# A change to a kernel

A Trainium2 kernel in raw Bass. Each change is traced through the code before it is run; then its result is given, and at the end why.

## The inputs

From the reference program:

~~~python
kernel_name = 'mk_vit_tower_d2_tok_img768_r4_90d567'
~~~

The reference program's inputs, by name, type and shape:

~~~text
x: float32 [64, 3, 224, 224]
L0_tok_W: float32 [192, 768]
L0_tok_b: float32 [192]
L0_tok_class_token: float32 [1, 192]
L0_tok_pos_embed: float32 [197, 192]
L0_attn_proj_w: float32 [192, 192]
L0_attn_proj_b: float32 [192]
L0_ffn_w_fc: float32 [768, 192]
L0_ffn_b_fc: float32 [768]
L0_ffn_w_proj: float32 [192, 768]
L0_ffn_b_proj: float32 [192]
L0_ffn_alpha_e: float32 [3]
L0_ffn_alpha_r: float32 [3]
L1_attn_W_qkv: float32 [192, 2304]
L1_attn_W_0: float32 [768, 192]
L1_ffn_w1: float32 [768, 192]
L1_ffn_b1: float32 [768]
L1_ffn_alpha_w1: float32 [768]
L1_ffn_alpha_a1: float32 [192]
L1_ffn_w2: float32 [192, 768]
L1_ffn_b2: float32 [192]
L1_ffn_alpha_w2: float32 [192]
L1_ffn_alpha_a2: float32 [768]
~~~

## The kernel

This version passes the check below. Parts that the changes do not touch are left out, as marked.

~~~python
from contextlib import ExitStack
import numpy as np
import concourse.bass as bass
from concourse import mybir
F32 = mybir.dt.float32
F16 = mybir.dt.float16
BF16 = mybir.dt.bfloat16
I32 = mybir.dt.int32
ALU = mybir.AluOpType
ACT = mybir.ActivationFunctionType
AX = mybir.AxisListType
P = 128
D = 192
KH = 96
LO = D - P
PATCH_K = 6
SEQ = 197
TAIL = SEQ - P
ROWS = (P, TAIL)
COLS = (slice(0, P), slice(P, SEQ))
# ... lines 21 to 25 left out
NQ = 64
NK = SEQ - NQ
NK1 = P - NQ
# ... lines 29 to 33 left out
PARTS = ((0, 0), (0, 1), (1, 0))
FIRST = P - TAIL
REST = TAIL - FIRST
# ... lines 37 to 42 stand in the diff
        def sb(name, shape, dt=F32):
            return ctx.enter_context(nc.sbuf_tensor(name, shape, dt))
        S = {
            "h": sb("h", [P, n_img, 2, D]),
            "stats": sb("stats", [P, n_img * 2, 6]),
            "mean": sb("mean", [P, n_img * 2]),
            "moments": sb("moments", [P, n_img * 2, 2]),
            "shift": sb("shift", [P, n_img * 2]),
            "growth": sb("growth", [P, n_img * 2]),
            "rstd": sb("rstd", [P, n_img * 2]),
            "ident": sb("ident", [P, P]),
            "ident16": sb("ident16", [P, P], F16),
            "ident_b": sb("ident_b", [P, P], BF16),
            "pw": sb("pw", [P, 2, 3, D], F16),
            "pb": sb("pb", [P, D]),
# ... lines 58 to 61 left out
            "wqkv": sb("wqkv", [P, 2, 2, 3 * HID], F16),
            "wo": sb("wo", [P, 2, HC, D], F16),
# ... lines 64 to 99 left out
def stage_tools(nc, ctx):
    def sb(name, shape, dt=F32):
        return ctx.enter_context(nc.sbuf_tensor(name, shape, dt))
    def ps(name, shape, dt=F32):
        return ctx.enter_context(nc.psum_tensor(name, shape, dt))
    def sem(name):
        return ctx.enter_context(nc.semaphore(name))
    return sb, ps, sem
def ahead(s):
    return s.count("'") - s.count("^")
def later(value):
    return not (isinstance(value, int) and value <= 0)
def rounds(eng, order, count, step, after=None, first=1):
    after = after or {}
    shifts = [ahead(s) for s in order]
    tails = [k - ahead(s) for s in order for k in after.get(s.strip("'^"), {})]
    def round_of(i, like):
        for s in order:
            if 0 <= like + ahead(s) < count:
                step(s.strip("'^"), i + ahead(s), like + ahead(s))
            if isinstance(i, int):
                extra = after.get(s.strip("'^"), {}).get(i + ahead(s))
                if extra:
                    extra()
    start = max([first - min(shifts)] + [k + 1 for k in tails])
    turns = (count - max(shifts) - start) // 2
    turns = turns if turns >= 2 else 0
    for i in range(-max(shifts), start):
        round_of(i, i)
    if turns:
        with eng.Fori(0, turns) as u:
            for k in range(2):
                round_of(2 * u + start + k, start + k)
    for i in range(start + 2 * turns, count - min(shifts)):
        round_of(i, i)
def embed_attend(nc, A, S, n_img):
    h, RAW_FROM, RAW_SIZE = S["h"], 50, 13 * 2 * D
    count = n_img // 2
    SP = SEQ + 1
    SCALE = float(16) ** -0.5
    LAST_NORM = 15
    PIECES = PATCH_K // 2
# ... lines 142 to 148 stand in the diff
        sb, ps, sem = stage_tools(nc, ctx)
        if n_img * 2 * D >= RAW_FROM * 2 * D + RAW_SIZE:
            flat = h[:].rearrange("p i c d -> p (i c d)")
            free, front = flat[:, RAW_FROM * 2 * D:], flat[:, 10 * 2 * D:RAW_FROM * 2 * D]
        else:
            free, front = sb("raw_weights", [P, RAW_SIZE])[:], sb("raw_tokens", [P, 4 * 2 * D])[:]
# ... lines 155 to 166 left out
        a_a1 = raw(P, D)
        a_a2 = raw(P, HID)
        c1b = raw(P, D)
# ... lines 170 to 175 stand in the diff
        below = sb("below", [P, 2, 3])
        EDGES = sorted({r * e for r in RATIO_CHOICES for e in EMBED_CHOICES})
        SPANS = [slice(lo, hi) for lo, hi in zip([0] + EDGES, EDGES)]
# ... lines 179 to 184 left out
        moments, growth, shift = S["moments"], S["growth"], S["shift"]
        ones = sb("ones", [P, P], F16)
        pb_high = sb("pb_high", [P, D], F16)
# ... lines 188 to 195 stand in the diff
        pr = [sb(f"pr{b}", [P, NK]) for b in range(2)]
        prs = [sb(f"prs{b}", [P, 2, NK], F16) for b in range(2)]
        pt = [sb(f"pt{b}", [P, 2, 2 * P], F16) for b in range(2)]
        o = [sb(f"o{b}", [P, 3, 2, NQ], F16) for b in range(2)]
# ... lines 200 to 205 left out
        tokens = [ps(f"tokens{m}", [P, 512]) for m in range(2)]
        bank_x = [ps(f"bank_x{part}", [KH, 2, 2, 256], F16) for part in range(2)]
        bank_s = ps("bank_s", [P, 512])
        bank_p = ps("bank_p", [P, 2, 512], F16)
        bank_o = ps("bank_o", [P, 512])
        bank_r = ps("bank_r", [P, 512])
        (tok_loaded, masks_loaded, quantised_loaded, step, tok_hi, early_hi, tok_split, pb_split, masked, weights_hi,
# ... lines 213 to 218 stand in the diff
        root_step_done = sem("a_root_step_done")
        (constants, aggregated, xn_made, xn_hi, xn_split, turned_x, xt_taken, scored, max_found, max_made, exp_made, sum_inverted, pr_hi, pr_split,
         turned_p, pt_done, mixed, o_hi, o_split, projected, h_done) = map(sem, (
             "a_constants", "a_aggregated", "a_xn_made", "a_xn_hi", "a_xn_split", "a_turned_x", "a_xt_taken", "a_scored", "a_max_found", "a_max_made",
             "a_exp_made", "a_sum_inverted", "a_pr_hi", "a_pr_split", "a_turned_p", "a_pt_done", "a_mixed", "a_o_hi", "a_o_split",
             "a_projected", "a_h_done"))
# ... lines 225 to 230 stand in the diff
        def own(m):
            return slice(m * NQ, (m + 1) * NQ)
        with nc.Block() as block:
            @block.sync
            def _(sp):
                def load(s, p, like):
                    b = like % 2
# ... lines 238 to 244 stand in the diff
                def load_quantised():
                    for dst, src in quantised_loads:
# ... lines 247 to 253 stand in the diff
                    last = nc.gpsimd.memset(patches[q][:, :, 0:1], 0.0)
                last.then_inc(zeroed, 1)
                g = nc.gpsimd
                for tile, value in ((zero, 0.0), (eps, EPS), (minus_half, -0.5), (three_halves, 1.5), (unit, 1.0)):
                    last = g.memset(tile[:], value)
                last.then_inc(constants, 1)
                pool.wait_ge(constants, 1)
                def job(s, p, like):
                    b, kind = like % 2, s[0]
                    if kind == "l":
# ... lines 264 to 271 stand in the diff
                        return
                    moment = lambda k: mv[:, :, :, k].rearrange("p b j -> p (b j)")
                    both = bass.ds(4 * (p - 1), 8)
                    if n == 1:
                        pool.wait_ge(aggregated, p + 1)
                        last = g.tensor_tensor(var[:], moment(1), eps[:], ALU.add)
# ... lines 278 to 304 left out
            def _(act):
                def copy(dst, src):
                    return nc.scalar.activation(dst, src, ACT.Copy)
                def high_fc(k):
                    def make():
                        act.wait_ge(masked, 1)
                        for n, span in enumerate(SPANS):
                            last = nc.scalar.activation(S["fc"][:, 0, k, span], r_fc[:, k, span], ACT.Copy, scale=coef[:, k, n:n + 1])
                        last.then_inc(weights_hi, 1)
                    return make
                def high_fp():
                    act.wait_ge(masked, 2)
                    copy(S["fp"][:, 0], r_fp[:]).then_inc(weights_hi, 1)
                def job(s, p, like):
                    b, kind = like % 2, s[0]
# ... lines 320 to 328 stand in the diff
                            act.wait_ge(xn_split, p - 1)
                        for m in range(2):
                            for c in range(2):
# ... lines 332 to 335 left out
                    elif kind == "x":
                        act.wait_ge(xn_made, p + 1)
                        if later(p - 1):
# ... lines 339 to 349 left out
                    elif kind == "e":
# ... lines 351 to 357 left out
                        if later(p - 1):
                            act.wait_ge(turned_p, p - 1)
                        copy(prs[b][:, 0, :], pr[b][:]).then_inc(pr_hi, 1)
                    elif kind == "g":
                        act.wait_ge(mixed, p + 1)
                        act.wait_ge(sum_inverted, p + 1)
                        if later(p - 1):
                            act.wait_ge(projected, p - 1)
                        for m in range(2):
                            last = nc.scalar.activation(o[b][own(m), :, m], bank_o[own(m), 0:D].rearrange("p (r j) -> p j r", j=3), ACT.Copy,
                                                        scale=rinv[b][own(m), 0:1])
# ... lines 369 to 374 stand in the diff
                act.wait_ge(zeroed, 1)
                rounds(act, ACT_ORDER, count, job, {"h1": {3: high_fc(0), 4: high_fc(1), 6: high_fp}}, first=2)
            @block.tensor
            def _(pe):
                t = nc.tensor
                spare = tokens[0][:, 0:2 * D].rearrange("p (k d) -> p k d", k=2)
                last_steps = {("t", 4): 12, ("s", 3): 14, ("t", 3): 10, ("s", 2): 5, ("t", 2): 10, ("s", 1): 5, ("t", 1): 10, ("j", 1): 10}
                def work(n):
                    keep_working(t, n, spare, tok_w[:, 0, 0, 0:P], tok_w[:, 0, 0:2, :])
                def job(s, p, like):
                    b, kind = like % 2, s[0]
                    if isinstance(p, int) and (kind, count - p) in last_steps:
                        pe.wait_ge(taken[0], count)
                        work(last_steps[kind, count - p])
                    if kind == "E":
                        m = int(s[1])
# ... lines 391 to 408 stand in the diff
                        if later(p):
                            pe.wait_ge(xt_taken, p)
                        else:
                            pe.wait_ge(early_hi, 1)
                        for part in range(2):
                            for m in range(2):
                                for c in range(2):
                                    for k in range(2):
                                        last = t.transpose(bank_x[part][:, k, m, COLS[c]], xs[b][0:ROWS[c], part, m, c, k * KH:(k + 1) * KH],
# ... lines 418 to 450 left out
                    elif kind == "j":
                        pe.wait_ge(o_split, p + 1)
                        if later(p):
                            pe.wait_ge(h_done, p)
                        else:
                            pe.wait_ge(pb_split, 1)
                        t.matmul(bank_r[:, 0:D], ones[:], pb_two[:], start=True, stop=False)
                        for j in range(3):
                            for part in range(2):
                                last = t.matmul(bank_r[:, 0:D], o[b][:, j].rearrange("p m r -> p (m r)"), S["pw"][:, part, j, :],
# ... lines 461 to 466 stand in the diff
            def _(dve):
                done = [0]
                v = nc.vector
                def then(ins):
                    done[0] += 1
                    ins.then_inc(step, 1)
                    dve.wait_ge(step, done[0])
                def coefficients():
                    dve.wait_ge(masks_loaded, 16 * len(mask_loads))
                    for j, r in enumerate(RATIO_CHOICES):
                        for i, e in enumerate(EMBED_CHOICES):
# ... lines 478 to 492 left out
                    last.then_inc(masked, 1)
# ... lines 494 to 511 left out
                def mask_fp():
# ... lines 513 to 516 left out
                    last.then_inc(masked, 1)
# ... lines 518 to 523 left out
                def low_fc(k):
                    def make():
                        dve.wait_ge(weights_hi, k + 1)
# ... lines 527 to 531 left out
                def low_fp():
                    dve.wait_ge(weights_hi, 3)
                    then(v.tensor_tensor(S["fp"][:, 1], r_fp[:], S["fp"][:, 0], ALU.subtract))
                def means():
                    dve.wait_ge(quantised_loaded, 16 * len(quantised_loads))
# ... lines 537 to 539 left out
                    then(v.reduce_sum(m2[:], a_a2[:], AX.X))
                    then(v.tensor_scalar(m2[:], m2[:], 1.0 / HID, None, ALU.mult))
                    then(v.reciprocal(S["inv_a2"][:], m2[:]))
                def job(s, p, like):
# ... lines 544 to 555 stand in the diff
                        last.then_inc(counted[n], 1)
                    elif kind == "r":
                        for m in range(2):
                            dve.wait_ge(counted[m], p + 1)
                        if later(p - b):
# ... lines 561 to 580 left out
                    elif kind == "p":
                        dve.wait_ge(pr_hi, p + 1)
                        v.tensor_tensor(prs[b][:, 1, :], pr[b][:], prs[b][:, 0, :], ALU.subtract).then_inc(pr_split, 1)
# ... lines 584 to 600 left out
                    elif kind == "s":
                        dve.wait_ge(h_done, p + 1)
                        v.memset(gate[:, 3:4], 0.0)
                        for m in range(2):
                            v.bn_stats(S["stats"][0:NQ, 2 * (2 * p + m), :], h[0:NQ, 2 * p + m, 0, :])
# ... lines 606 to 608 left out
                v.memset(ones[:], 1.0)
                v.memset(part[:], 0.0)
                v.memset(c1b[:], 0.0)
# ... lines 612 to 617 stand in the diff
                then(v.tensor_copy(pb_high[:], S["pb"][:]))
                then(v.tensor_tensor(pb_rest[:], S["pb"][:], pb_high[:], ALU.subtract))
                then(v.tensor_scalar(pb_row[:], pb_high[:], S["ident"][:, 0:1], None, ALU.mult))
                v.scalar_tensor_tensor(out=pb_two[:], in0=pb_rest[:], scalar=S["ident"][:, 1:2], in1=pb_row[:], op0=ALU.mult, op1=ALU.add)\
# ... lines 622 to 627 stand in the diff
def norm_tables(nc, sb, sem, S, tag, keys=False):
    n = S["mean"].shape[1]
    tmp = [sb(f"{tag}_tmp{k}", [P, n])[:] for k in range(3)] if keys else [S["shift"][:], S["growth"][:], S["moments"][:, :, 0]]
    step, root_ready = sem(f"{tag}_step"), sem(f"{tag}_root_ready")
# ... lines 632 to 635 left out
    def vector(dve):
        done = [0]
        def then(ins):
            done[0] += 1
            ins.then_inc(step, 1)
            dve.wait_ge(step, done[0])
# ... lines 642 to 645 left out
        then(v.scalar_tensor_tensor(out=tmp[0], in0=tmp[0], scalar=half / 2, in1=tmp[0], op0=ALU.mult, op1=ALU.mult))
# ... lines 647 to 663 left out
    def scalar(act):
        act.wait_ge(step, VARIANCE)
# ... lines 666 to 674 left out
    end = turns - (1 + deepest) // 2
# ... lines 676 to 684 left out
def mlp_0(nc, A, S, n_img):
    h, hl, mean, rstd = S["h"], left_tokens(S), S["mean"], S["rstd"]
    count = n_img // 2
# ... lines 688 to 691 left out
    DVE_ORDER = "n' w0 w1 w2 w3 w4 w5 x' f^".split()
    with ExitStack() as ctx:
        sb, ps, sem = stage_tools(nc, ctx)
# ... lines 695 to 698 left out
        free = sb("m_raw_weights", [P, 2 * 3 * HID])
# ... lines 700 to 711 left out
        (keys_added, xn_made, turned, xt_hi, xt_split, fc_made, gelu_made, hid_hi, hid_split, made_y, bias_added, h_done) = map(sem, (
            "m_keys_added", "m_xn_made", "m_turned", "m_xt_hi", "m_xt_split", "m_fc_made", "m_gelu_made", "m_hid_hi", "m_hid_split", "m_made_y",
            "m_bias_added", "m_h_done"))
        (quantised_loaded, qkv_loaded, wo_loaded, step, keys_scaled, weights_hi, quantised_done, qkv_done) = map(sem, (
            "m_quantised_loaded", "m_qkv_loaded", "m_wo_loaded", "m_step", "m_keys_scaled", "m_weights_hi", "m_quantised_done", "m_qkv_done"))
        norm_v, norm_s = norm_tables(nc, sb, sem, S, "n1", keys=True)
        quantised_loads = [(r_w1, A["w1"]), (a_w1, A["alpha_w1_rows"]), (a_w1c, A["alpha_w1_cols"]), (r_w2, A["w2"]), (a_w2, A["alpha_w2"])]
        with nc.Block() as block:
            @block.sync
            def _(sp):
                for dst, src in quantised_loads:
                    sp.dma_start(dst, src).then_inc(quantised_loaded, 16)
                for p in range(count):
                    if p == 16:
                        sp.wait_ge(quantised_done, 1)
                        for k in range(2):
                            sp.dma_start(r_qkv[:, k], A["wqkv"][:, k]).then_inc(qkv_loaded, 16)
                    if p == 22:
                        sp.wait_ge(qkv_done, 1)
                        sp.dma_start(r_wo, A["wo"]).then_inc(wo_loaded, 16)
                    m, row = divmod(p, LEFT_PAIRS)
                    sp.wait_ge(h_done, p + 1)
                    sp.dma_start(h[TAIL:P, 2 * p, 1, :], h[0:FIRST, 2 * p + 1, 1, :]).then_inc(S["moved"], 16)
                    sp.dma_start(hl[row * REST:(row + 1) * REST, m, :], h[FIRST:TAIL, 2 * p + 1, 1, :]).then_inc(S["moved"], 16)
            @block.vector
            def _(dve):
                v = nc.vector
                done = [0]
                def then(ins):
                    done[0] += 1
                    ins.then_inc(step, 1)
                    dve.wait_ge(step, done[0])
                def scales():
                    dve.wait_ge(quantised_loaded, 16 * len(quantised_loads))
# ... lines 746 to 788 left out
                def low_wo():
                    dve.wait_ge(weights_hi, 5)
                    then(v.tensor_tensor(S["wo"][:, 1], r_wo[:], S["wo"][:, 0], ALU.subtract))
                def low_qkv(n):
                    k, part = n // 2, slice((n % 2) * QKV_PART, (n % 2 + 1) * QKV_PART)
                    def make():
                        dve.wait_ge(weights_hi, 1 + n)
                        then(v.tensor_tensor(S["wqkv"][:, 1, k, part], r_qkv[:, k, part], S["wqkv"][:, 0, k, part], ALU.subtract))
# ... lines 797 to 799 left out
                def job(s, p, like):
# ... lines 801 to 809 left out
                    elif kind == "x":
                        dve.wait_ge(xt_hi, p + 1)
                        v.tensor_tensor(xt[b][:, 2, :], bank_x[0][:, 0:PAIR], xt[b][:, 0, :], ALU.subtract)
                        v.tensor_tensor(xt[b][LO:P, 1, :], bank_x[1][LO:P, 0:PAIR], xt[b][LO:P, 1, :], ALU.subtract).then_inc(xt_split, 1)
                    elif kind == "w":
                        f = int(s[1])
                        dve.wait_ge(hid_hi, HC * p + f + 1)
                        v.tensor_tensor(hid[b][:, 1, f, :], act_out[(2 * b + f) % 4][:], hid[b][:, 0, f, :], ALU.subtract).then_inc(hid_split, 1)
# ... lines 818 to 846 left out
            def _(act):
                def copy(dst, src):
                    return nc.scalar.activation(dst, src, ACT.Copy)
# ... lines 850 to 855 left out
                def high_qkv(n):
                    k, part = n // 2, slice((n % 2) * QKV_PART, (n % 2 + 1) * QKV_PART)
                    def make():
                        act.wait_ge(keys_scaled, k + 1)
                        copy(S["wqkv"][:, 0, k, part], r_qkv[:, k, part]).then_inc(weights_hi, 1)
                    return make
                def high_wo():
                    act.wait_ge(wo_loaded, 16)
                    copy(S["wo"][:, 0], r_wo).then_inc(weights_hi, 1)
                def job(s, p, like):
# ... lines 866 to 884 left out
                    else:
                        f = int(s[1])
                        act.wait_ge(gelu_made, HC * p + f + 1)
                        copy(hid[b][:, 0, f, :], act_out[(2 * b + f) % 4][:]).then_inc(hid_hi, 1)
# ... lines 889 to 891 left out
            def _(pe):
# ... lines 893 to 895 left out
                def job(s, p, like):
                    b = like % 2
                    if s == "T":
# ... lines 899 to 903 left out
                        for m in range(2):
                            for c in range(2):
                                lo, x = m * SEQ + c * P, xn[b][0:ROWS[c], m, c, :]
# ... lines 907 to 921 left out
                    else:
# ... lines 923 to 925 left out
                        for m in range(2):
                            for c in range(2):
                                lo = m * SEQ + c * P
# ... lines 929 to 935 left out
def attention_1(nc, S, n_img):
# ... lines 937 to 939 left out
    FLIP_ROWS = (P, TAIL + 11)
# ... lines 941 to 945 left out
    DVE_ORDER = ("m5^ v2 n' r4^ w^^ r5^ q5 m0 v3 x' l4^ r0 m1 q0' o0^ q1' m2 r1 q2' "
                 "m3 q3' o1^ v0' r2 m4 r3 v1' q4' o2^").split()
    POOL_ORDER = ("p3^ p4^ l3^ p5^ k^^ p0 l5^ l0 p1 p2 l1 l2").split()
    JOBS = [s for s in PE_ORDER if s[0] in "xqvw"]
# ... lines 950 to 956 left out
    def job_before(s, i):
        at = JOBS.index(s) - 2
        for back in range(3):
# ... lines 960 to 965 left out
    def later(value):
        return not (isinstance(value, int) and value <= 0)
    with ExitStack() as ctx:
        sb, ps, sem = stage_tools(nc, ctx)
# ... lines 970 to 989 left out
        flipped = [sem(f"b_flipped{r}") for r in range(3)]
        low_by_v, low_by_p = sem("b_low_by_v"), sem("b_low_by_p")
        ready = sem("b_ready")
        max_made = [sem(f"b_max_made{c}") for c in range(2)]
        freed = [sem(f"b_freed{c}") for c in range(2)]
        (xn_made, xt_hi, xt_split, qk_hi, qk_split, v_hi, v_split, inverted, prob_made,
         high_made, mixed, ot_hi, ot_split, filled, cleared, x_ready, q_ready, v_ready, w_ready, h_updated) = map(sem, (
# ... lines 997 to 1002 left out
        left_taken, left_gathered, left_ready, left_added = map(sem, (
            "b_left_taken", "b_left_gathered", "b_left_ready", "b_left_added"))
        norm_v, norm_s = norm_tables(nc, sb, sem, S, "n2")
        def own(odd):
            return slice(odd * SEQ, (odd + 1) * SEQ)
        def at(c, odd):
# ... lines 1009 to 1017 left out
        def made(s, img):
# ... lines 1019 to 1023 left out
        def run(eng, order, step):
# ... lines 1025 to 1029 left out
            first, end = max(2, 1 - min(shifts)), n_img - max(shifts)
# ... lines 1031 to 1041 left out
        with nc.Block() as block:
            @block.tensor
            def _(pe):
# ... lines 1045 to 1055 left out
                def step(s, kind, n, img, like, odd):
# ... lines 1057 to 1072 left out
                    if kind == "x":
                        pe.wait_ge(xn_made, img + 1)
                        for c in range(2):
                            x, one, lo = xn[0:ROWS[c], c, :], S["ident"][0:ROWS[c], 0:ROWS[c]], at(c, odd)
# ... lines 1077 to 1104 left out
                    elif kind == "m":
# ... lines 1106 to 1110 left out
                        b, lo = (odd + n // 2) % 2, (n % 2) * SEQ
# ... lines 1112 to 1138 left out
            def _(act):
                norm_s(act)
                def copy(dst, src):
                    return nc.scalar.activation(dst, src, ACT.Copy)
                def step(s, kind, n, img, like, odd):
# ... lines 1144 to 1146 left out
                    if kind == "x":
# ... lines 1148 to 1150 left out
                        copy(xt[:, 0:2], banks[:, k, 0:2 * SEQ].rearrange("p (h t) -> p h t", h=2)).then_inc(xt_hi, 1)
# ... lines 1152 to 1156 left out
                    elif kind == "v":
# ... lines 1158 to 1160 left out
                        copy(val[odd][0:ROWS[c], 0, c, col:col + VH], banks[0:ROWS[c], k, 0:VH]).then_inc(v_hi, 1)
# ... lines 1162 to 1177 left out
                    elif kind == "h":
# ... lines 1179 to 1181 left out
                        copy(halves[n % 3][:, :, 0, :, 0:SEQ], pr[n % 3][:]).then_inc(high_made, 1)
                    elif kind == "o":
# ... lines 1184 to 1188 left out
                        copy(ot[:, 0, 2 * n:2 * n + 2, own(odd)], bank_o[:, (odd + n) % 2, 0:2 * SEQ].rearrange("p (f t) -> p f t", f=2)).then_inc(ot_hi, 1)
# ... lines 1190 to 1197 left out
            def _(dve):
# ... lines 1199 to 1206 left out
                def step(s, kind, n, img, like, odd):
# ... lines 1208 to 1219 left out
                    elif kind == "q":
                        dve.wait_ge(qk_hi, PAIRS * img + n + 1)
                        v.scalar_tensor_tensor(out=qk[:, n, 1], in0=banks[:, k, 0:2 * SEQ].rearrange("p (g t) -> p g t", g=2), scalar=QK_SCALE,
                                               in1=qk[:, n, 0], op0=ALU.mult, op1=ALU.subtract).then_inc(qk_split, 1)
# ... lines 1224 to 1243 left out
                    elif kind == "o":
                        dve.wait_ge(ot_hi, 3 * img + n + 1)
                        low(ot[:, 1, 2 * n:2 * n + 2, own(odd)], bank_o[:, (odd + n) % 2, 0:2 * SEQ].rearrange("p (f t) -> p f t", f=2),
                            ot[:, 0, 2 * n:2 * n + 2, own(odd)]).then_inc(ot_split, 1)
                    elif kind == "w":
# ... lines 1249 to 1253 left out
                        dve.wait_ge(*made(s, img))
# ... lines 1255 to 1261 left out
                def add_left(m, y):
                    x = hl[0:rows_left[m], m, :]
                    dve.wait_ge(left_ready, m + 1)
                    v.tensor_tensor(x, y[0:rows_left[m]], x, ALU.add).then_inc(left_added, 1)
# ... lines 1266 to 1270 left out
            def _(sp):
                def step(n, img, odd):
                    for c in range(2):
                        sp.wait_ge(*low_made(img, n, c))
                        if later(PAIRS * img + n - 3):
                            sp.wait_ge(mixed, PAIRS * img + n - 3)
                        at, rows = c * P, FLIP_ROWS[c]
# ... lines 1278 to 1283 left out
            def _(pool):
# ... lines 1285 to 1292 left out
                def step(s, kind, n, img, like, odd):
                    if kind == "l":
                        pool.wait_ge(high_made, PAIRS * img + n + 1)
                        for c in range(2):
                            nc.gpsimd.tensor_tensor(halves[n % 3][0:ROWS[c], c, 1, :, 0:SEQ], pr[n % 3][0:ROWS[c], c],
                                                    halves[n % 3][0:ROWS[c], c, 0, :, 0:SEQ], ALU.subtract).then_inc(low_by_p, 1)
# ... lines 1299 to 1314 left out
def mlp_1(nc, S, out, n_img):
# ... lines 1316 to 1323 left out
    count = len(groups)
    def rows(tile):
        return rows_left[tile[1]] if tile[0] == "left" else P
    def column(tile):
        return 4 * tile[1] + 3 if tile[0] == "left" else 4 * tile[0] + tile[1]
    def tokens(tile):
# ... lines 1330 to 1347 left out
    with ExitStack() as ctx:
        sb, ps, sem = stage_tools(nc, ctx)
# ... lines 1350 to 1359 left out
        stored = [sem(f"z_stored{b}") for b in range(2)]
        (xn_made, quantised, turned, xt_done, fc_made, gelu_made, clipped, done_by_s, done_by_p, made_y, scaled, h_done, scaled_rstd) = map(sem, (
            "z_xn_made", "z_quantised", "z_turned", "z_xt_done", "z_fc_made", "z_gelu_made", "z_clipped", "z_done_by_s", "z_done_by_p",
            "z_made_y", "z_scaled", "z_h_done", "z_scaled_rstd"))
        norm_v, norm_s = norm_tables(nc, sb, sem, S, "n3")
# ... lines 1365 to 1377 left out
        with nc.Block() as block:
# ... lines 1379 to 1418 left out
            def _(pool):
                slots = h[:].rearrange("p i c d -> p (i c) d")
                def add_stream(g):
                    b = g % 2
                    pool.wait_ge(scaled, g + 1)
                    for lo, hi, r in halves(g):
                        x, at = res[b][0:r, lo:hi, :], [column(tile) for tile in groups[g][lo:hi]]
# ... lines 1426 to 1431 left out
                def round_chunk(f):
                    def make(g):
# ... lines 1434 to 1437 left out
                        nc.gpsimd.tensor_scalar(hid[g % 2][:, f, 0:n], act_out[(HC * g + f) % 4][:, 0:n], S["inv_a2"][:, 0:1],
                                                ROUND + float(LOW_BITS), ALU.mult, ALU.add).then_inc(done_by_p, 1)
# ... lines 1440 to 1442 left out
            def _(sp):
                def store(g):
                    b = g % 2
                    sp.wait_ge(h_done, g + 1)
                    for k, tile in enumerate(groups[g]):
                        for i, lo, hi, row in pieces(tile):
                            if g == count - 1 and k % 2:
                                continue
                            sp.dma_start(out[i, lo:hi, :], res[b][row:row + hi - lo, k, :]).then_inc(stored[b], 16)
                in_turn([(store, 0)])
                for g in (count - 2, count - 1):
                    sp.wait_ge(stored[g % 2], stores(g))
            @block.scalar
            def _(act):
# ... lines 1457 to 1481 left out
                act.wait_ge(h_done, count)
                for k in (1, 3):
                    for i, lo, hi, row in pieces(groups[last][k]):
                        act.dma_start(out[i, lo:hi, :], res[last % 2][row:row + hi - lo, k, :]).then_inc(stored[last % 2], 16)
            @block.tensor
            def _(pe):
# ... lines 1488 to 1490 left out
                def turn_x(g):
# ... lines 1492 to 1496 left out
                    for k in range(2):
                        for m, tile in enumerate(groups[g]):
                            lo, r = starts(g)[m], rows(tile)
# ... lines 1500 to 1513 left out
                def down(g):
# ... lines 1515 to 1518 left out
                    for m, tile in enumerate(groups[g]):
                        lo, r = starts(g)[m], rows(tile)
# ... lines 1521 to 1527 left out
def laid_out(inp):
    import numpy as np
    f = {k: np.asarray(v) for k, v in inp.items()}
    x = f["x"]
    n = x.shape[0]
    npat = 14
    def halves(a):
        return a.reshape(2, KH, -1).transpose(1, 0, 2)
    def stacks(a):
        return np.stack([a[0:P], np.concatenate([a[P:D], a[P:D]])], axis=1)
    def chunks(a):
        return a.reshape(HC, P, -1).transpose(1, 0, 2)
    def rows(a, m=P):
# ... lines 1541 to 1550 stand in the diff
        "proj_w": f["L0_attn_proj_w"].T.reshape(3, NQ, D).transpose(1, 0, 2),
        "proj_b": rows(f["L0_attn_proj_b"]),
        "fc": stacks(f["L0_ffn_w_fc"].T),
        "fc_b": f["L0_ffn_b_fc"].reshape(HC, P).T,
# ... lines 1555 to 1559 left out
        "identity": np.eye(P, dtype=np.float32),
        "wqkv": stacks(np.concatenate([qk, qkv[:, 2].reshape(D, HID)], axis=1)),
# ... lines 1562 to 1572 left out
def kernel(**inputs):
# ... lines 1574 to 1577 left out
    arrays, A = {}, {}
    for name, a in laid_out(inputs).items():
        a = np.ascontiguousarray(a)
        arrays[f"in_{name}"] = a
        A[name] = nc.dram_tensor(f"in_{name}", a.shape, mybir.dt.from_np(a.dtype), kind="ExternalInput").ap()
# ... lines 1583 to 1587 left out
~~~

## The check

Each version is built for the chip and then run in the instruction-level simulator with its race detector on. The run must end, and the outputs must be finite and agree with the reference within bounds. A version can fail by a data race, a semaphore race, a deadlock, NaN or inf, wrong values, a read of memory that it has not written, or a refusal by the build. The simulator fills memory that was never written with NaN and refuses most reads of bytes that still belong to an earlier tile.

## Change 1, to the kernel above

~~~diff
--- before.py
+++ after.py
@@ -37,6 +37,9 @@
 LEFT_PAIRS = P // REST
 EMBED_CHOICES = (96, 144, 192)
 RATIO_CHOICES = (2, 3, 4)
+LATE = SEQ - P - NQ
+MAIN = SEQ - LATE
+LATE_IMAGES = P // LATE
 def build(nc, A, out):
     n_img = A["x"].shape[0]
     with ExitStack() as ctx:
@@ -142,7 +145,7 @@
     ROOT_GUESS = 1597463007.0
     PE_ORDER = ("E1 t^^^^ x^^^ j^^^^^ m^^^^ E0' s^^^").split()
     ACT_ORDER = ("h1 n^^^ k^^^^ x^^^ h0' e^^^^ g^^^^^").split()
-    DVE_ORDER = ("b1^ r^ i^^^^^ s^^^^^^^ f^^^^^^ m^^^^ x^^^ a0 p^^^^ b0 o^^^^^ t^^^^ a1").split()
+    DVE_ORDER = ("b0^ b1^ r^ i^^^^^ s^^^^^^^ f^^^^^^ m^^^^ x^^^ a0 p^^^^ o^^^^^ t^^^^ a1").split()
     POOL_ORDER = ("l00 l01 l02 l10 l11 q1^ q2^ q3^ q4^ q5^ l12 q6^ q7^ q8^ q9^ q10^ "
                  "q11^ q12^ q13^ q14^ q15^").split()
     with ExitStack() as ctx:
@@ -170,6 +173,16 @@
         r_pw = raw(P, 3, D)
         r_tok = front[:, 0:PATCH_K * D].rearrange("p (k d) -> p k d", k=PATCH_K)
         cls_b = front[:, PATCH_K * D:(PATCH_K + 2) * D].rearrange("p (c d) -> p c d", c=2)
+        late = n_img * LATE
+        late_tiles = [LATE * len(range(k, min(k + LATE_IMAGES, n_img))) for k in range(0, n_img, LATE_IMAGES)]
+        assert len(late_tiles) <= 4
+        at = (PATCH_K + 2) * D
+        r_late = front[:, at:at + PATCH_K * late].rearrange("p (k t) -> p k t", k=PATCH_K)
+        at += PATCH_K * late
+        late_parts = front[:, at:at + PATCH_K * late].bitcast(F16).rearrange("p (a k t) -> p a k t", a=2, k=PATCH_K)
+        at += PATCH_K * late
+        late_pos, late_cls = (front[0:LATE * LATE_IMAGES, at + k * D:at + (k + 1) * D] for k in range(2))
+        late_res = S["wo"][:].rearrange("p a f d -> p (a f d)")[:, 0:2 * D * len(late_tiles)].bitcast(F32).rearrange("p (n d) -> p n d", d=D)
         tok_w = sb("tok_w", [P, 2, PATCH_K, D], F16)
         posb = sb("posb", [P, 2, D])
         alpha = sb("alpha", [P, 6])
@@ -188,8 +201,10 @@
         pb_rest = raw(P, D)
         pb_row = raw(P, D)
         pb_two = sb("pb_two", [P, D], F16)
-        patches = [sb(f"patches{q}", [P, PATCH_K, SEQ]) for q in range(4)]
-        parts = [sb(f"parts{m}", [P, 2, PATCH_K, SEQ + 1], F16) for m in range(2)]
+        patches = [sb(f"patches{q}", [P, PATCH_K, MAIN]) for q in range(4)]
+        size = 4 * PATCH_K * MAIN
+        parts = [S["wqkv"][:].rearrange("p a b n -> p (a b n)")[:, 0:size].rearrange("p (m a k t) -> p m a k t", m=2, a=2, k=PATCH_K),
+                 sb("parts1", [P, 2, 2, PATCH_K, MAIN], F16)]
         xn = [sb(f"xn{b}", [P, 2, 2, D]) for b in range(2)]
         xs = [sb(f"xs{b}", [P, 2, 2, 2, D], F16) for b in range(2)]
         xt = [sb(f"xt{b}", [KH, 2, 2, 2, SP], F16) for b in range(2)]
@@ -213,6 +228,8 @@
          zeroed) = map(sem, (
              "w_tok_loaded", "w_masks_loaded", "w_quantised_loaded", "w_step", "w_tok_hi", "w_early_hi", "w_tok_split",
              "w_pb_split", "w_masked", "w_weights_hi", "t_zeroed"))
+        (late_loaded, late_hi, late_split, late_made, late_added, late_moved) = map(sem, (
+            "t_late_loaded", "t_late_hi", "t_late_split", "t_late_made", "t_late_added", "t_late_moved"))
         loaded = [sem(f"t_loaded{q}") for q in range(4)]
         patch_hi, patch_split, made, taken, counted = ([sem(f"t_{name}{m}") for m in range(2)] for name in (
             "patch_hi", "patch_split", "made", "taken", "counted"))
@@ -225,6 +242,7 @@
         tok_loads = [(r_tok, A["tok_w"]), (posb[:, 0, :], A["pos"][0:P, :]), (posb[0:TAIL, 1, :], A["pos"][P:SEQ, :]),
                      (cls_b[:, 0, :], A["cls_bias"][0:P, :]), (cls_b[0:TAIL, 1, :], A["cls_bias"][P:SEQ, :]),
                      (S["ident"][:], A["identity"]), (r_pw[0:NQ], A["proj_w"]), (r_pw[NQ:P], A["proj_w"]), (S["pb"][:], A["proj_b"])]
+        late_loads = [(r_late, A["x_late"]), (late_pos, A["pos_late"]), (late_cls, A["cls_late"])]
         mask_loads = [(alpha[:, 0:3], A["alpha_e"]), (alpha[:, 3:6], A["alpha_r"]), (below[:], A["below"]),
                       (r_fc[:], A["fc"]), (r_fp[:], A["fproj"]), (S["fc_bias"][:], A["fc_b"]), (S["fp_bias"][:], A["fproj_b"])]
         quantised_loads = [(a_a1[:], A["alpha_a1"]), (a_a2[:], A["alpha_a2"]), (S["q1_bias"][:], A["b1"]), (S["q2_bias"][:], A["b2"])]
@@ -238,7 +256,14 @@
                     for m in range(2):
                         if later(p - 1):
                             sp.wait_ge(patch_split[m], PIECES * (p - 1))
-                        sp.dma_start(patches[2 * b + m][:, :, 1:SEQ], A["x"][2 * p + m]).then_inc(loaded[2 * b + m], 16)
+                        sp.dma_start(patches[2 * b + m][:, :, 1:MAIN], A["x"][2 * p + m]).then_inc(loaded[2 * b + m], 16)
+                    if p == 0:
+                        sp.wait_ge(late_added, 1)
+                    if p > 2:
+                        sp.wait_ge(counted[0], p - 2)
+                    for i in (2 * p, 2 * p + 1):
+                        row = LATE * (i % LATE_IMAGES)
+                        sp.dma_start(h[NQ:NQ + LATE, i, 1, :], late_res[row:row + LATE, i // LATE_IMAGES, :]).then_inc(late_moved, 16)
                 def load_masks():
                     for dst, src in mask_loads:
                         sp.dma_start(dst, src).then_inc(masks_loaded, 16)
@@ -247,7 +272,9 @@
                         sp.dma_start(dst, src).then_inc(quantised_loaded, 16)
                 for dst, src in tok_loads:
                     sp.dma_start(dst, src).then_inc(tok_loaded, 16)
-                rounds(sp, ["d"], count, load, {"d": {1: load_masks, 3: load_quantised}}, first=3)
+                for dst, src in late_loads:
+                    sp.dma_start(dst, src).then_inc(late_loaded, 16)
+                rounds(sp, ["d"], count, load, {"d": {1: load_masks, 3: load_quantised}}, first=count)
             @block.gpsimd
             def _(pool):
                 for q in range(4):
@@ -264,8 +291,8 @@
                         m, piece = int(s[1]), int(s[2])
                         if piece == 0:
                             pool.wait_ge(patch_hi[m], p + 1)
-                        x, k = parts[m], slice(2 * piece, 2 * piece + 2)
-                        g.tensor_tensor(x[:, 1, k, 0:SEQ], patches[2 * b + m][:, k], x[:, 0, k, 0:SEQ], ALU.subtract).then_inc(patch_split[m], 1)
+                        x, k = parts[b][:, m], slice(2 * piece, 2 * piece + 2)
+                        g.tensor_tensor(x[:, 1, k], patches[2 * b + m][:, k], x[:, 0, k], ALU.subtract).then_inc(patch_split[m], 1)
                         return
                     n = int(s[1:])
                     if b == 0:
@@ -320,9 +347,9 @@
                     if kind == "h":
                         m = int(s[1])
                         act.wait_ge(loaded[2 * b + m], 8 * p + 16 - 8 * b)
-                        if later(p):
-                            act.wait_ge(made[m], p)
-                        copy(parts[m][:, 0, :, 0:SEQ], patches[2 * b + m][:]).then_inc(patch_hi[m], 1)
+                        if later(p - 1):
+                            act.wait_ge(made[1], p - 1)
+                        copy(parts[b][:, m, 0], patches[2 * b + m][:]).then_inc(patch_hi[m], 1)
                     elif kind == "n":
                         act.wait_ge(root_step_done, LAST_NORM * (p + 2 - b))
                         if later(p - 1):
@@ -369,6 +396,8 @@
                         last.then_inc(o_hi, 1)
                 act.wait_ge(tok_loaded, 16 * len(tok_loads))
                 copy(tok_w[:, 0], r_tok).then_inc(tok_hi, 1)
+                act.wait_ge(late_loaded, 16 * len(late_loads))
+                copy(late_parts[:, 0], r_late).then_inc(late_hi, 1)
                 copy(S["pw"][:, 0], r_pw[:])
                 copy(S["ident16"][:], S["ident"][:])
                 copy(S["ident_b"][:], S["ident"][:]).then_inc(early_hi, 1)
@@ -391,18 +420,22 @@
                         pe.wait_ge(patch_hi[m], p + 1)
                         if later(p):
                             pe.wait_ge(taken[m], p)
-                        def product(c, k, pa, pb, **flags):
-                            return t.matmul(tokens[m][0:ROWS[c], c * D:(c + 1) * D], parts[m][:, pa, k, COLS[c]], tok_w[:, pb, k, :], **flags)
+                        else:
+                            pe.wait_ge(late_added, 1)
+                        def product(k, pa, pb, **flags):
+                            return t.matmul(tokens[m][:, 0:D], parts[b][:, m, pa, k, 0:P], tok_w[:, pb, k, :], **flags)
                         for k in range(PATCH_K):
                             for pb in range(2):
-                                product(0, k, 0, pb, start=(k == 0 and pb == 0), stop=False)
+                                product(k, 0, pb, start=(k == 0 and pb == 0), stop=False)
                         for k in range(PATCH_K):
                             if k % 2 == 0:
                                 pe.wait_ge(patch_split[m], PIECES * p + k // 2 + 1)
-                            product(0, k, 1, 0, start=False, stop=(k == PATCH_K - 1))
-                        for k in range(PATCH_K):
-                            for n, (pa, pb) in enumerate(PARTS):
-                                last = product(1, k, pa, pb, start=(k == 0 and n == 0), stop=(k == PATCH_K - 1 and n == 2))
+                            last = product(k, 1, 0, start=False, stop=(k == PATCH_K - 1))
+                        if m == 1:
+                            for k in range(PATCH_K):
+                                for n, (pa, pb) in enumerate(PARTS):
+                                    last = t.matmul(tokens[1][:, D:2 * D], parts[b][:, :, pa, k, P:MAIN], tok_w[:, pb, k, :],
+                                                    start=(k == 0 and n == 0), stop=(k == PATCH_K - 1 and n == 2))
                         last.then_inc(made[m], 1)
                     elif kind == "x":
                         pe.wait_ge(xn_split, p + 1)
@@ -461,6 +494,14 @@
                                                 start=False, stop=(j == 2 and part == 1))
                         last.then_inc(projected, 1)
                 pe.wait_ge(tok_split, 1)
+                pe.wait_ge(late_split, 1)
+                for n, rows in enumerate(late_tiles):
+                    first = LATE * LATE_IMAGES * n
+                    for k in range(PATCH_K):
+                        for j, (pa, pb) in enumerate(PARTS):
+                            last = t.matmul(tokens[n // 2][0:rows, (n % 2) * D:(n % 2 + 1) * D], late_parts[:, pa, k, first:first + rows],
+                                            tok_w[:, pb, k, :], start=(k == 0 and j == 0), stop=(k == PATCH_K - 1 and j == 2))
+                last.then_inc(late_made, 1)
                 rounds(pe, PE_ORDER, count, job, first=2)
                 work(22)
             @block.vector
@@ -544,12 +585,14 @@
                     b, kind, n = like % 2, s[0], int(s[1:]) if s[1:] else 0
                     if kind == "a":
                         dve.wait_ge(made[n], p + 1)
-                        for c in range(2):
-                            last = v.tensor_tensor(h[0:ROWS[c], 2 * p + n, c, :], tokens[n][0:ROWS[c], c * D:(c + 1) * D],
-                                                   posb[0:ROWS[c], c, :], ALU.add)
+                        last = v.tensor_tensor(h[:, 2 * p + n, 0, :], tokens[n][:, 0:D], posb[:, 0, :], ALU.add)
+                        if n == 1:
+                            for m in range(2):
+                                last = v.tensor_tensor(h[0:NQ, 2 * p + m, 1, :], tokens[1][own(m), D:2 * D], posb[0:NQ, 1, :], ALU.add)
                         last.then_inc(taken[n], 1)
                     elif kind == "b":
-                        dve.wait_ge(taken[n], p + 1)
+                        dve.wait_ge(taken[1], p + 1)
+                        dve.wait_ge(late_moved, 32 * (p + 1))
                         v.memset(gate[:, n:n + 1], 0.0)
                         for c in range(2):
                             last = v.bn_stats(st[b][0:ROWS[c], 2 * n + c, :], h[0:ROWS[c], 2 * p + n, c, :])
@@ -612,6 +655,9 @@
                 then(v.memset(gc[:], 0.0))
                 dve.wait_ge(tok_hi, 1)
                 v.tensor_tensor(tok_w[:, 1], r_tok, tok_w[:, 0], ALU.subtract).then_inc(tok_split, 1)
+                dve.wait_ge(late_hi, 1)
+                v.tensor_tensor(late_parts[:, 1], r_late, late_parts[:, 0], ALU.subtract).then_inc(late_split, 1)
+                then(v.tensor_tensor(late_pos, late_pos, late_cls, ALU.add))
                 dve.wait_ge(tok_loaded, 16 * len(tok_loads))
                 v.tensor_tensor(posb[:, 0, :], posb[:, 0, :], cls_b[:, 0, :], ALU.add)
                 then(v.tensor_tensor(posb[0:TAIL, 1, :], posb[0:TAIL, 1, :], cls_b[0:TAIL, 1, :], ALU.add))
@@ -622,6 +668,10 @@
                     .then_inc(pb_split, 1)
                 dve.wait_ge(early_hi, 1)
                 then(v.tensor_tensor(S["pw"][:, 1], r_pw[:], S["pw"][:, 0], ALU.subtract))
+                dve.wait_ge(late_made, 1)
+                for n, rows in enumerate(late_tiles):
+                    last = v.tensor_tensor(late_res[0:rows, n, :], tokens[n // 2][0:rows, (n % 2) * D:(n % 2 + 1) * D], late_pos[0:rows], ALU.add)
+                last.then_inc(late_added, 1)
                 units = {1: coefficients, 2: hidden_columns, 3: mask_fc_bias, 4: mask_fp, 5: mask_fp_bias, 6: low_fc(0), 7: low_fc(1),
                          8: low_fp, 9: means}
                 rounds(dve, DVE_ORDER, count, job, {"a1": units}, first=2)
@@ -1541,10 +1591,14 @@
         return np.broadcast_to(a.reshape(1, -1), (m, a.size))
     qkv = f["L1_attn_W_qkv"].reshape(D, DH, 3, HEADS).transpose(0, 2, 3, 1)
     qk = qkv[:, 0:2].reshape(D, 2, PAIRS, P).transpose(0, 2, 1, 3).reshape(D, 2 * HID)
+    patches = x.reshape(n, 3, npat, 2, 8, npat, 16).transpose(0, 4, 6, 1, 3, 2, 5).reshape(n, P, PATCH_K, npat * npat)
     cls_bias = np.concatenate([f["L0_tok_class_token"].reshape(1, D), rows(f["L0_tok_b"], SEQ - 1)], axis=0)
     below = np.array([[[float(q < e) for e in EMBED_CHOICES] for q in (p, P + p % LO)] for p in range(P)], np.float32)
     return {
-        "x": x.reshape(n, 3, npat, 2, 8, npat, 16).transpose(0, 4, 6, 1, 3, 2, 5).reshape(n, P, PATCH_K, npat * npat),
+        "x": patches[:, :, :, 0:MAIN - 1],
+        "x_late": patches[:, :, :, MAIN - 1:].transpose(1, 2, 0, 3).reshape(P, PATCH_K, n * LATE),
+        "pos_late": np.tile(f["L0_tok_pos_embed"][MAIN:], (LATE_IMAGES, 1)),
+        "cls_late": rows(f["L0_tok_b"], LATE * LATE_IMAGES),
         "tok_w": f["L0_tok_W"].reshape(D, 3, 2, 8, 16).transpose(3, 4, 1, 2, 0).reshape(P, PATCH_K, D),
         "pos": f["L0_tok_pos_embed"],
         "cls_bias": cls_bias,
~~~

### Trace

1. The diff, hunk by hunk.
 - Constants: LATE = 197-128-64 = 5, MAIN = 192, LATE_IMAGES = 25.
 - DVE_ORDER: b0 moves beside b1, both one round behind a0/a1.
 - New views: `r_late`, `late_parts`, `late_pos`, `late_cls` in `front`; `late_res` in `S["wo"]`.
 - `patches` shrinks to 192 columns. `parts[0]` moves into `S["wqkv"]`, `parts[1]` is new; both are now indexed by pair parity.
 - Six new semaphores, and `late_loads`.
 - sync: loads 191 columns, and per pair two SBUF-to-SBUF DMAs into h rows 64..68, counted on `late_moved`.
 - gpsimd and scalar: new `parts` indexing; the reuse wait becomes made[1] >= p-1. `late_hi` copy added.
 - tensor: late matmuls before the rounds; E1 makes tail tokens 128..191 of both images in tokens[1][:, D:2D].
 - vector: job a splits the tail, job b waits taken[1] and `late_moved`; `late_split`, `late_added` added.
 - laid_out: x cut, x_late, pos_late, cls_late.

2. Do the views fit? n_img is the first dimension of `x`, 64. Then late = 320 and the tiles are 125, 125, 70 rows. In `front` (40*384 = 15360 floats) `at` runs 1536, 3456, 5376, and late_cls ends at 5760. HID = HC*P; PE and mlp code use S["wo"] as [P, 2, HC, D], and HC = 6 would give 2304 fp16 against 1152 used. wqkv would hold 2*2*2304 = 9216 fp16 against size = 4*6*192 = 4608. parts1 is 9216 bytes, against 2*9504 for the old two. SBUF use falls, so no space question remains.

3. Who writes each new operand before its read? `r_late`, `late_pos`, `late_cls` come by DMA. ACT waits `late_loaded` at 16*3, the full total, before making late_hi. DVE waits `late_hi`, makes the low part and adds late_cls to late_pos through `then`. PE waits tok_split and late_split, so both halves of `tok_w` and `late_parts` exist. DVE waits `late_made` before reading PSUM and writing late_res. SP waits `late_added` before the first move. The chain is complete.

4. PSUM. Late tile 0 uses tokens[0][:, 0:192], tile 1 tokens[0][:, 192:384], tile 2 tokens[1]. Each group finishes before the next start clears the bank's bits, and the Trainium skill on PSUM says only bits are cleared, not data. E waits late_added at p = 0, else taken[m] >= p. The second group in tokens[1] starts after the first stops, and `made[1]` follows both. Job a reads after made[1]. No bank overlap is left unordered.

5. Operand legality of E1's tail: `parts[b][:, :, pa, k, P:MAIN]` is [128, 2, 64], a stationary operand of 128 columns in two strided runs, giving 128 output partitions. Partition comes from dim 0. The skill names no ban on a multi-dim stationary pattern; a builder objection remains only a small possibility. `tokens[1][own(m), D:2*D]` starts at partition 64 for m = 1, with posb and h at 0. One input is PSUM and one SBUF, so the two-SBUF-input quadrant warning does not apply.

6. parts reuse. ACT writing parts[b] for pair p waits made[1] >= p-1, so E1(p-2) is done, and E0(p-2) precedes it on PE, whose matmuls complete in program order. Pool waits patch_hi >= p+1, after ACT. patches are refilled after patch_split counts 3*(p-1), which covers pair p-2. Column 0 keeps the memset zero. This closes.

7. Does SP stall? `rounds(sp, ["d"], ..., first=count)` gives start = count and turns = 0, so every p is an int. Step 0 sends patches then waits late_added, which needs only loads already issued. Masks are loaded after p = 1, where DVE unit 1 needs them. Step p > 2 waits counted[0] >= p-2, meaning b0 of pair p-3, which needs taken[1] >= p-2 and moves for pairs up to p-3. Those were issued earlier. No cycle.

8. Do moves overwrite live weights? Image 10 (p = 5) lies in r_tok's place. Reads of r_tok, r_late, cls_b and late_pos precede late_added through waits. Images from 50 (p = 25) wait counted[0] >= 23, after the units at 1..9. This closes, apart from left-out bodies.

9. The `late_moved` count. Writer: each pair issues `...then_inc(late_moved, 16)` twice, so 32 per pair. Reader: `dve.wait_ge(late_moved, 32 * (p + 1))`. Is only one pair in flight when a threshold is tested?
 - SP p = 0: waits late_added, then moves images 0 and 1.
 - SP p = 1: `later(p - 1)` is later(0), false; `p > 2` false. Images 2 and 3 are issued with no wait.
 - SP p = 2: the patch wait is patch_split >= 3, about pair 0's pool work; nothing on late_moved or counted. Images 4 and 5 follow.
 Up to six DMAs, 96 increments, can be outstanding on one semaphore while b0(0) waits for 32.

10. Does something order those six? All are issued by SP, but the skill's DMA page says completion is not FIFO per issuing engine, and that two in-flight DMAs sharing a semaphore let a later one's early increments fill the count. Here it is worse: for HWDGE, outer dims are 5 partitions, so k = 5 and the sequencer posts 16-5 = 11 of the 16 at once without data. Six DMAs can post 66 before any byte lands, passing 32.
 The bn_stats over h[0:69] of image 0 could then read rows 64..68 unwritten.

11. Does the gate help in a middle trip? At p = 10 SP waits counted[0] >= 8, so pairs 0..7 are counted, while pairs 8, 9, 10 may be in flight. b0(8) waits 288; the floor is 256, and pairs 9 and 10 can supply the 32. At the last pair alone the threshold is the whole total. The gate bounds the flight to three pairs, not one.

12. Contrast with `loaded`: four semaphores, and each refill of a slot waits for patch_split, which follows ACT's wait on that slot. There each count has one DMA outstanding. `late_moved` has no such split.

13. Weighing: arithmetic, space, PSUM and slot reuse close. The wait on `late_moved` can be met by different DMAs' increments from the first trip on, on every schedule where SP runs ahead, and no printed line prevents it. The missing order on h rows 64..68 is the consequence of the same fault, so the semaphore race ranks ahead of a data race or an unwritten read. The forecast is a semaphore race at b0 for the first pair.

Verdict before the run: it fails with a semaphore race (chance of passing: 12 in 100).

### Result

The version was refused by the build.

~~~text
AssertionError: matmul: the stationary operand (lhsT) lowers to [[9216, 128], [2304, 2], [1, 64]], which must be a [K, M] pattern with exactly one free dimension (got 3 dims including the partition dim); slice or rearrange lhsT so its free dims merge (the compiler back end: "RHS AP can only have one free dimension")
  line 505, in _: rounds(pe, PE_ORDER, count, job, first=2)
  line 131, in rounds: round_of(i, i)
  line 122, in round_of: step(s.strip("'^"), i + ahead(s), like + ahead(s))
  line 437, in job: last = t.matmul(tokens[1][:, D:2 * D], parts[b][:, :, pa, k, P:MAIN], tok_w[:, pb, k, :],
~~~

## Trying a fix

The builder takes a stationary operand with one free dimension. In `parts[b][:, :, pa, k, P:MAIN]`, added by the change, 128 is the partition count, 2 the images and 64 the tail tokens. One image holds 2 * 6 * 192 = 2304 elements, so the two runs of 64 cannot merge. Step 5 saw this pattern but judged a refusal unlikely. A repair must give each matmul a stationary operand with one free dimension: one group per image, written to `tokens[1][own(c), D:2 * D]`, keeps the layout and what job `a` reads.

The refusal also hides the fault of steps 9 to 11: three pairs can be in flight on `late_moved`. A semaphore per pair parity, with the move of pair p gated on `counted[0]` reaching p - 1, leaves each semaphore one pair.

~~~diff
--- before.py
+++ after.py
@@ -229,6 +229,7 @@
              "w_tok_loaded", "w_masks_loaded", "w_quantised_loaded", "w_step", "w_tok_hi", "w_early_hi", "w_tok_split",
              "w_pb_split", "w_masked", "w_weights_hi", "t_zeroed"))
-        (late_loaded, late_hi, late_split, late_made, late_added, late_moved) = map(sem, (
-            "t_late_loaded", "t_late_hi", "t_late_split", "t_late_made", "t_late_added", "t_late_moved"))
+        (late_loaded, late_hi, late_split, late_made, late_added) = map(sem, (
+            "t_late_loaded", "t_late_hi", "t_late_split", "t_late_made", "t_late_added"))
+        late_moved = [sem(f"t_late_moved{b}") for b in range(2)]
         loaded = [sem(f"t_loaded{q}") for q in range(4)]
         patch_hi, patch_split, made, taken, counted = ([sem(f"t_{name}{m}") for m in range(2)] for name in (
@@ -260,9 +261,9 @@
                     if p == 0:
                         sp.wait_ge(late_added, 1)
-                    if p > 2:
-                        sp.wait_ge(counted[0], p - 2)
+                    if p > 1:
+                        sp.wait_ge(counted[0], p - 1)
                     for i in (2 * p, 2 * p + 1):
                         row = LATE * (i % LATE_IMAGES)
-                        sp.dma_start(h[NQ:NQ + LATE, i, 1, :], late_res[row:row + LATE, i // LATE_IMAGES, :]).then_inc(late_moved, 16)
+                        sp.dma_start(h[NQ:NQ + LATE, i, 1, :], late_res[row:row + LATE, i // LATE_IMAGES, :]).then_inc(late_moved[b], 16)
                 def load_masks():
                     for dst, src in mask_loads:
@@ -433,8 +434,9 @@
                             last = product(k, 1, 0, start=False, stop=(k == PATCH_K - 1))
                         if m == 1:
-                            for k in range(PATCH_K):
-                                for n, (pa, pb) in enumerate(PARTS):
-                                    last = t.matmul(tokens[1][:, D:2 * D], parts[b][:, :, pa, k, P:MAIN], tok_w[:, pb, k, :],
-                                                    start=(k == 0 and n == 0), stop=(k == PATCH_K - 1 and n == 2))
+                            for c in range(2):
+                                for k in range(PATCH_K):
+                                    for n, (pa, pb) in enumerate(PARTS):
+                                        last = t.matmul(tokens[1][own(c), D:2 * D], parts[b][:, c, pa, k, P:MAIN], tok_w[:, pb, k, :],
+                                                        start=(k == 0 and n == 0), stop=(k == PATCH_K - 1 and n == 2))
                         last.then_inc(made[m], 1)
                     elif kind == "x":
@@ -593,5 +595,5 @@
                     elif kind == "b":
                         dve.wait_ge(taken[1], p + 1)
-                        dve.wait_ge(late_moved, 32 * (p + 1))
+                        dve.wait_ge(late_moved[b], 16 * p + 32 - 16 * b)
                         v.memset(gate[:, n:n + 1], 0.0)
                         for c in range(2):
~~~

Each stationary slice is now 128 by 64 in one run, and the two groups write separate quadrants, one after the other. The threshold 16 * p + 32 - 16 * b equals 32 times the pairs of that parity so far, and pair p + 2 moves only after `b0` of pair p has waited. The earlier gate closes no cycle, since pair p's patches go out before it. Left: one more semaphore, the vector block not yet built, and left-out bodies. A pass is more likely than not. Chance of passing: 68 in 100.

The patched version passed the check.

The run confirms that per-image tail groups pass the build and the simulator; the patched version was not run on a chip. For the check the patch cures the fault. It gives up the joint tail product: 36 matmuls replace 18, and 36 is the number of tail matmuls per pair before change 1. SP also moves one pair fewer ahead. Storing both tails side by side in `parts` is another place to mend. The `late_moved` hunks were not tested alone, so the race is not proven by a run.

## Why change 1 failed

The deciding rule is the builder's, as its message states it: the stationary operand must be a [K, M] pattern with exactly one free dimension. Dimensions of count 1 aside, two free dimensions merge into one only where the outer step equals the inner step times the inner count, and here 2304 is not 1 * 64. Before the change, `parts[m][:, pa, k, COLS[c]]` fixed the image by choosing the buffer, so each operand was a single slice of tokens. The change brought the image dimension into the operand.

On a chip. The build refuses this version, so no program exists and nothing reaches a chip.

The trace in hindsight. Step 5 went wrong. It described the operand as "two strided runs" and then took not having found a ban as near permission. The printed code gave a hint: `o[b][:, j].rearrange("p m r -> p (m r)")` merges the free dimensions of another matmul's stationary operand before use. Trying the same merge on the tail slice would have shown that it cannot be done.

Step 2 also miscounted: the old two `parts` took 2 * 4752 = 9504 bytes per partition, not 2 * 9504. The total still falls.

Step 13 forecast a semaphore race as the result, and the refusal came first. The reasoning of steps 9 to 11 is sound all the same: the increments of the next two pairs were ordered neither after the wait of `b0` nor after the increments which that wait counted. In the patched version pair p + 1 counts on the other semaphore, and the gate at `p - 1` orders the increments of pair p + 2 after that wait.

To carry over. When a change gives a matmul's stationary operand more than one free dimension, write out the step and count of each. Dimensions of count 1 aside, if an outer step is not the inner step times the inner count, the two cannot merge and, outside DoubleRow, the builder's one-free-dimension rule refuses the operand.
